# Narrow-block path on the Vector engine in the expert loop, and a new transpose order when gathered rows are turned

A Trainium2 kernel in raw Bass, reviewed for correctness before it was run.

## The reference

~~~python
import numpy as np
import jax
import jax.numpy as jnp
def _softmax(x, axis=-1):
    return jax.nn.softmax(x, axis=axis)
def _gelu(x):
    return jax.nn.gelu(x, approximate=True)
def _silu(x):
    return jax.nn.silu(x)
def _sigmoid(x):
    return jax.nn.sigmoid(x)
def _layernorm(x, axis=-1, eps=1e-05):
    m = jnp.mean(x, axis=axis, keepdims=True)
    v = jnp.var(x, axis=axis, keepdims=True)
    return (x - m) / jnp.sqrt(v + eps)
def _scatter_add(tgt, idx, src, axis=0):
    return tgt.at[idx].add(src)
def _segment_sum(src, seg, n):
    return jax.ops.segment_sum(src, seg, n)
kernel_name = 'mk_perceiver_d1_seqx_r2_3056ba'
def setup_inputs(seed: int=0):
    np.random.seed(seed)
    _w = jnp.asarray
    def _rec_inputs():
        import jax
        import jax.numpy as jnp
        _rk = jax.random.key(seed)
        x = -0.0003929 + 0.9999 * jax.random.normal(jax.random.fold_in(_rk, 1), (8, 64, 512), jnp.float32)
        _lenS = 64 - jax.random.randint(jax.random.fold_in(_rk, 7), (8,), 0, max(1, 64 // 4) + 1, jnp.int32)
        _lenS2 = 1601 - jax.random.randint(jax.random.fold_in(_rk, 8), (8,), 0, max(1, 1601 // 4) + 1, jnp.int32)
        _ctx_768P = jax.random.normal(jax.random.fold_in(_rk, 11), (8, 16, 384), jnp.float32)
        _ctx_768c = jax.random.dirichlet(jax.random.fold_in(_rk, 511), 0.3 * jnp.ones((16,), jnp.float32), (8, 1601))
        _ctx_768t = jnp.einsum('bsk,bkd->bsd', _ctx_768c, _ctx_768P)
        _ctx_768t = _ctx_768t * jax.lax.rsqrt(jnp.mean(jnp.square(_ctx_768t)) + 1e-12) * 0.953939
        ctx_768 = 2.09791e-05 + 1.00001 * (_ctx_768t + 0.3 * jax.random.normal(jax.random.fold_in(_rk, 611), (8, 1601, 384), jnp.float32))
        return (x, ctx_768)
    x, ctx_768 = _rec_inputs()
    def _L0_xattn_setup():
        import jax, jax.numpy as jnp
        import numpy as np
        QUERY_DIM = 512
        KEY_DIM = 384
        NUM_HEADS = 16
        HEAD_DIM = QUERY_DIM // NUM_HEADS
        SCALE = HEAD_DIM ** (-0.5)
        key = jax.random.key(seed)
        ks = jax.random.split(key, 11)
        B, Nq, Nk = (4, 2048, 512)
        s_q = QUERY_DIM ** (-0.5)
        s_k = KEY_DIM ** (-0.5)
        return {'query': jax.random.normal(ks[0], (B, Nq, QUERY_DIM), jnp.float32), 'key': jax.random.normal(ks[1], (B, Nk, KEY_DIM), jnp.float32), 'value': jax.random.normal(ks[2], (B, Nk, KEY_DIM), jnp.float32), 'Wq': jax.random.normal(ks[3], (QUERY_DIM, QUERY_DIM), jnp.float32) * s_q, 'bq': jnp.zeros((QUERY_DIM,), jnp.float32), 'Wk': jax.random.normal(ks[4], (KEY_DIM, QUERY_DIM), jnp.float32) * s_k, 'bk': jnp.zeros((QUERY_DIM,), jnp.float32), 'Wv': jax.random.normal(ks[5], (KEY_DIM, QUERY_DIM), jnp.float32) * s_k, 'bv': jnp.zeros((QUERY_DIM,), jnp.float32), 'Wo': jax.random.normal(ks[6], (QUERY_DIM, QUERY_DIM), jnp.float32) * s_q, 'bo': jnp.zeros((QUERY_DIM,), jnp.float32)}
    _L0_xattn_all = _L0_xattn_setup()
    _L0_xattn_in = {k: v for k, v in _L0_xattn_all.items() if k in ('Wq', 'bq', 'Wk', 'bk', 'Wv', 'bv', 'Wo', 'bo')}
    del _L0_xattn_all
    def _L0_attn_setup():
        import jax, jax.numpy as jnp
        import numpy as np
        import math
        B, T, D = (4, 1024, 512)
        H = 16
        HD = D // H
        LAT = 128
        ROPE = 32
        EPS = 1e-06
        def rms_norm(x, g):
            rms = jnp.sqrt(jnp.mean(x * x, axis=-1, keepdims=True) + EPS)
            return g * (x / rms)
        key = jax.random.key(seed)
        ks = jax.random.split(key, 7)
        s = lambda fan_in: 1.0 / math.sqrt(fan_in)
        x = jax.random.normal(ks[0], (B, T, D), dtype=jnp.float32)
        Wq = jax.random.normal(ks[1], (D, D), dtype=jnp.float32) * s(D)
        Wkv = jax.random.normal(ks[2], (D, LAT), dtype=jnp.float32) * s(D)
        Wk = jax.random.normal(ks[3], (LAT, H * ROPE), dtype=jnp.float32) * s(LAT)
        Wv = jax.random.normal(ks[4], (LAT, H * (HD - ROPE)), dtype=jnp.float32) * s(LAT)
        Wo = jax.random.normal(ks[5], (D, D), dtype=jnp.float32) * s(D)
        q_g = jnp.ones((HD,), dtype=jnp.float32)
        k_g = jnp.ones((ROPE,), dtype=jnp.float32)
        return {'x': x, 'Wq': Wq, 'Wkv': Wkv, 'Wk': Wk, 'Wv': Wv, 'Wo': Wo, 'q_g': q_g, 'k_g': k_g}
    _L0_attn_all = _L0_attn_setup()
    _L0_attn_in = {k: v for k, v in _L0_attn_all.items() if k in ('Wq', 'Wkv', 'Wk', 'Wv', 'Wo', 'q_g', 'k_g')}
    del _L0_attn_all
    def _L0_ffn_setup():
        import jax, jax.numpy as jnp
        import numpy as np
        NEG_INF = -1e+30
        def _moe_forward(x, router_w, router_b, w1, b1, w2, b2, top_k=2):
            B, S, D = x.shape
            E = router_w.shape[1]
            logits = jnp.einsum('bsd,de->bse', x, router_w) + router_b
            top_vals, top_idx = jax.lax.top_k(logits, top_k)
            keep = jax.nn.one_hot(top_idx, E, dtype=logits.dtype).sum(-2) > 0
            sparse_logits = jnp.where(keep, logits, NEG_INF)
            gating = jax.nn.softmax(sparse_logits, axis=-1)
            xf = x.reshape(-1, D)
            gf = gating.reshape(-1, E)
            h = jax.nn.relu(jnp.einsum('td,edh->eth', xf, w1) + b1[:, None, :])
            y = jnp.einsum('eth,ehd->etd', h, w2) + b2[:, None, :]
            out = jnp.einsum('etd,te->td', y, gf)
            return out.reshape(B, S, D)
        key = jax.random.key(seed)
        ks = jax.random.split(key, 5)
        B, S, D, E, H = (2, 1024, 512, 8, 2048)
        scale = 0.02
        return {'x': jax.random.normal(ks[0], (B, S, D), dtype=jnp.float32), 'router_w': jax.random.normal(ks[1], (D, E), dtype=jnp.float32) * scale, 'router_b': jnp.zeros((E,), dtype=jnp.float32), 'w1': jax.random.normal(ks[2], (E, D, H), dtype=jnp.float32) * scale, 'b1': jnp.zeros((E, H), dtype=jnp.float32), 'w2': jax.random.normal(ks[3], (E, H, D), dtype=jnp.float32) * scale, 'b2': jnp.zeros((E, D), dtype=jnp.float32)}
    _L0_ffn_all = _L0_ffn_setup()
    _L0_ffn_in = {k: v for k, v in _L0_ffn_all.items() if k in ('router_w', 'router_b', 'w1', 'b1', 'w2', 'b2')}
    del _L0_ffn_all
    return {'x': x, 'ctx_768': ctx_768, 'L0_xattn_Wq': _L0_xattn_in['Wq'], 'L0_xattn_bq': _L0_xattn_in['bq'], 'L0_xattn_Wk': _L0_xattn_in['Wk'], 'L0_xattn_bk': _L0_xattn_in['bk'], 'L0_xattn_Wv': _L0_xattn_in['Wv'], 'L0_xattn_bv': _L0_xattn_in['bv'], 'L0_xattn_Wo': _L0_xattn_in['Wo'], 'L0_xattn_bo': _L0_xattn_in['bo'], 'L0_attn_Wq': _L0_attn_in['Wq'], 'L0_attn_Wkv': _L0_attn_in['Wkv'], 'L0_attn_Wk': _L0_attn_in['Wk'], 'L0_attn_Wv': _L0_attn_in['Wv'], 'L0_attn_Wo': _L0_attn_in['Wo'], 'L0_attn_q_g': _L0_attn_in['q_g'], 'L0_attn_k_g': _L0_attn_in['k_g'], 'L0_ffn_router_w': _L0_ffn_in['router_w'], 'L0_ffn_router_b': _L0_ffn_in['router_b'], 'L0_ffn_w1': _L0_ffn_in['w1'], 'L0_ffn_b1': _L0_ffn_in['b1'], 'L0_ffn_w2': _L0_ffn_in['w2'], 'L0_ffn_b2': _L0_ffn_in['b2']}
def reference(x, ctx_768, L0_xattn_Wq, L0_xattn_bq, L0_xattn_Wk, L0_xattn_bk, L0_xattn_Wv, L0_xattn_bv, L0_xattn_Wo, L0_xattn_bo, L0_attn_Wq, L0_attn_Wkv, L0_attn_Wk, L0_attn_Wv, L0_attn_Wo, L0_attn_q_g, L0_attn_k_g, L0_ffn_router_w, L0_ffn_router_b, L0_ffn_w1, L0_ffn_b1, L0_ffn_w2, L0_ffn_b2):
    import jax
    import jax.numpy as jnp
    def _L0_xattn_ref(query, key, value, Wq, bq, Wk, bk, Wv, bv, Wo, bo):
        import jax, jax.numpy as jnp
        import numpy as np
        QUERY_DIM = 512
        KEY_DIM = 384
        NUM_HEADS = 16
        HEAD_DIM = QUERY_DIM // NUM_HEADS
        SCALE = HEAD_DIM ** (-0.5)
        B, Nq, _ = query.shape
        Nk = key.shape[1]
        q = (query @ Wq + bq).reshape(B, Nq, NUM_HEADS, HEAD_DIM).transpose(0, 2, 1, 3)
        k = (key @ Wk + bk).reshape(B, Nk, NUM_HEADS, HEAD_DIM).transpose(0, 2, 1, 3)
        v = (value @ Wv + bv).reshape(B, Nk, NUM_HEADS, HEAD_DIM).transpose(0, 2, 1, 3)
        attn = jnp.einsum('bhqd,bhkd->bhqk', q, k) * SCALE
        attn = jax.nn.softmax(attn, axis=-1)
        out = jnp.einsum('bhqk,bhkd->bhqd', attn, v)
        out = out.transpose(0, 2, 1, 3).reshape(B, Nq, QUERY_DIM)
        return out @ Wo + bo
    def _L0_attn_ref(x, Wq, Wkv, Wk, Wv, Wo, q_g, k_g):
        import jax, jax.numpy as jnp
        import numpy as np
        import math
        B, T, D = (4, 1024, 512)
        H = 16
        HD = D // H
        LAT = 128
        ROPE = 32
        EPS = 1e-06
        def rms_norm(x, g):
            rms = jnp.sqrt(jnp.mean(x * x, axis=-1, keepdims=True) + EPS)
            return g * (x / rms)
        b, t, d = x.shape
        q = (x @ Wq).reshape(b, t, H, HD).transpose(0, 2, 1, 3)
        q = rms_norm(q, q_g)
        kv = x @ Wkv
        k = (kv @ Wk).reshape(b, t, H, ROPE).transpose(0, 2, 1, 3)
        k = rms_norm(k, k_g)
        v_c = (kv @ Wv).reshape(b, t, H, HD - ROPE).transpose(0, 2, 1, 3)
        scores = jnp.einsum('bhtr,bhsr->bhts', q[..., :ROPE], k) / math.sqrt(HD)
        causal = jnp.triu(jnp.ones((t, t), dtype=bool), k=1)
        scores = jnp.where(causal, -jnp.inf, scores)
        probs = jax.nn.softmax(scores, axis=-1)
        out_c = jnp.einsum('bhts,bhsd->bhtd', probs, v_c)
        out = jnp.pad(out_c, ((0, 0), (0, 0), (0, 0), (0, ROPE)))
        out = out.transpose(0, 2, 1, 3).reshape(b, t, d)
        return out @ Wo
    def _L0_ffn_ref(x, router_w, router_b, w1, b1, w2, b2):
        import jax, jax.numpy as jnp
        import numpy as np
        NEG_INF = -1e+30
        def _moe_forward(x, router_w, router_b, w1, b1, w2, b2, top_k=2):
            B, S, D = x.shape
            E = router_w.shape[1]
            logits = jnp.einsum('bsd,de->bse', x, router_w) + router_b
            top_vals, top_idx = jax.lax.top_k(logits, top_k)
            keep = jax.nn.one_hot(top_idx, E, dtype=logits.dtype).sum(-2) > 0
            sparse_logits = jnp.where(keep, logits, NEG_INF)
            gating = jax.nn.softmax(sparse_logits, axis=-1)
            xf = x.reshape(-1, D)
            gf = gating.reshape(-1, E)
            h = jax.nn.relu(jnp.einsum('td,edh->eth', xf, w1) + b1[:, None, :])
            y = jnp.einsum('eth,ehd->etd', h, w2) + b2[:, None, :]
            out = jnp.einsum('etd,te->td', y, gf)
            return out.reshape(B, S, D)
        return _moe_forward(x, router_w, router_b, w1, b1, w2, b2, top_k=2)
    x = x + _L0_xattn_ref(_layernorm(x, axis=-1), ctx_768, ctx_768, L0_xattn_Wq, L0_xattn_bq, L0_xattn_Wk, L0_xattn_bk, L0_xattn_Wv, L0_xattn_bv, L0_xattn_Wo, L0_xattn_bo)
    x = x + _L0_attn_ref(_layernorm(x, axis=-1), L0_attn_Wq, L0_attn_Wkv, L0_attn_Wk, L0_attn_Wv, L0_attn_Wo, L0_attn_q_g, L0_attn_k_g)
    x = x + _L0_ffn_ref(_layernorm(x, axis=-1), L0_ffn_router_w, L0_ffn_router_b, L0_ffn_w1, L0_ffn_b1, L0_ffn_w2, L0_ffn_b2)
    return x
_drawn_inputs = setup_inputs
def setup_inputs(seed=0):
    import zlib
    import numpy as np
    out = dict(_drawn_inputs(seed))
    spreads = {'L0_xattn_bq': (0.0, 0.1),
     'L0_xattn_bk': (0.0, 0.1),
     'L0_xattn_bv': (0.0, 0.1),
     'L0_xattn_bo': (0.0, 0.1),
     'L0_attn_q_g': (1.0, 0.2),
     'L0_attn_k_g': (1.0, 0.2),
     'L0_ffn_router_b': (0.0, 0.1),
     'L0_ffn_b1': (0.0, 0.1),
     'L0_ffn_b2': (0.0, 0.1)}
    factors = {}
    for name, (base, spread) in spreads.items():
        noise = np.random.default_rng([zlib.crc32(name.encode()), seed]).standard_normal(out[name].shape)
        drawn = base * np.exp(spread * noise) if base else spread * noise
        out[name] = jnp.asarray(drawn.astype(out[name].dtype))
    for name, factor in factors.items():
        out[name] = (out[name] * factor).astype(out[name].dtype)
    return out
~~~

## The kernel before

This version passed the check below.

Parts that the change does not touch are left out, as marked.

~~~python
from contextlib import ExitStack
import concourse.bass as bass
from concourse import mybir
ALU = mybir.AluOpType
ACT = mybir.ActivationFunctionType
AX = mybir.AxisListType
F32 = mybir.dt.float32
F32R = mybir.dt.float32r
U32 = mybir.dt.uint32
I32 = mybir.dt.int32
P = 128
BANK = 512
LN_EPS = 1e-5
def kernel_body(nc, x, ctx_t, wq, bq_t, wk, bk_t, wv, bv_t, wo, bo, router_w, router_b,
                                w1, b1_t, w2, b2, out):
    B, NQ, D = x.shape
    DC, NK = ctx_t.shape[1:]
    T = B * NQ
    TT = T // P
    KD = D // P
    KC = DC // P
    HEADS, HD = 16, D // 16
    HPG = P // HD
    GROUPS = HEADS // HPG
    STEPS = HEADS // 2
    SCALE = float(HD) ** -0.5
    E, _, HID = w1.shape
    KT = (NK + P - 1) // P
    KLAST = NK - (KT - 1) * P
    CHUNK_TILES = [3, 3, 3, 4]
    CHUNKS = len(CHUNK_TILES)
    TILE0 = [sum(CHUNK_TILES[:c]) for c in range(CHUNKS)]
    KEY0 = [P * t for t in TILE0]
    KEYS = [min(NK, KEY0[c] + P * CHUNK_TILES[c]) - KEY0[c] for c in range(CHUNKS)]
    KEYS_EVEN = [n + n % 2 for n in KEYS]
    NKE = NK + NK % 2
    NK_PAD = -(-NK // 16) * 16
    KEYS_PAD = -(-max(KEYS_EVEN) // 16) * 16
    HALF = P // 2
    assert sum(CHUNK_TILES) == KT and max(KEYS_EVEN) <= BANK and T == BANK and D == BANK
    FULL = CHUNKS - 1
    assert len(set(KEYS[:FULL])) == 1
    UNITS = [2 + n for n in CHUNK_TILES]
    UNIT0 = [sum(UNITS[:c]) for c in range(CHUNKS)]
    HALF_UNITS = sum(UNITS)
    BATCH_UNITS = 2 * HALF_UNITS
    PROJ_BANKS = 3
    assert HALF_UNITS % PROJ_BANKS == 0
    HG = HID // (4 * P)
    HT = HID // P
    HIGH_LANES, CROSS_LANES, LOW_LANES = slice(0, E), slice(32, 32 + E), slice(64, 64 + E)
    LANES = 64 + E
    TOP_K = 2
    REST = P // 4
    BLOCK = P + REST
    ROWS = (P, REST)
    BT = len(ROWS)
    MOST = -(-T // BLOCK)
    assert TT == D // P
    MAX_BLOCKS = (TOP_K * T + (E - 1) * (BLOCK - 1)) // BLOCK + 1
    TABLE = MAX_BLOCKS + 1
    q_dram = nc.dram_tensor("q_scratch", (D, T), F32, kind="Internal").ap()
    rinv_dram = nc.dram_tensor("rinv_scratch", (2 * STEPS, NQ), F32, kind="Internal").ap()
    xn_dram = nc.dram_tensor("xn_scratch", (T, D), F32, kind="Internal").ap()
# ... lines 65 to 68 left out
    with ExitStack() as stack:
        def sb(name, shape, dt, where=stack):
            return where.enter_context(nc.sbuf_tensor(name, shape, dt))
        def sem(name):
            return stack.enter_context(nc.semaphore(name))
        ps = stack.enter_context(nc.psum_tensor("ps", [P, 8, BANK], F32))
        SCORE_BANK, PROJ_BANK, PV_BANK = 0, 4, 7
# ... lines 76 to 101 left out
        LOW = 4 * (2 * KT * D + STEPS * NKE + 2 * KT * P + NK_PAD + 2 * STEPS * P + STEPS * NQ)
# ... lines 103 to 175 left out
        gates_mix = place("gates_mix", [LANES, T], F32R, moe)
        place("stage2_rest", [P, 3 * KD - BT - 1, D], F32, moe)
        rw_raw = place("rw_raw", [P, KD, E], F32, moe)
        rw_hi = place("rw_hi", [P, KD, E], F32R, moe)
# ... lines 180 to 184 left out
        before = place("before", [P, P], F32, moe)
        slot_no = place("slot_no", [P, BLOCK], F32, moe)
        b1_cur = sb("b1_cur", [P, 1, HT], F32, moe)
        token_no = sb("token_no", [P, TT], F32, moe)
# ... lines 189 to 191 left out
        others = sb("others", [P, TT, E], F32, moe)
        idx_next = sb("idx_next", [P, BT], U32, moe)
        idx_cur = sb("idx_cur", [P, BT], U32, moe)
        gate_next = sb("gate_next", [P, BT], F32, moe)
        gate_cur = sb("gate_cur", [P, BT], F32, moe)
        key_raw = sb("key_raw", [P, 1, TT], F32, moe)
        key_wrap = sb("key_wrap", [P, 1, TT], F32, moe)
# ... lines 199 to 218 left out
        PAD = E // 2
# ... lines 220 to 227 left out
        left2 = sb("left2", [P, TABLE], F32, moe)
        narrow = sb("narrow", [P, TABLE], I32, moe)
        table_f = sb("table_f", [P, TABLE + 1], F32, moe)
        table = sb("table", [P, TABLE + 1], I32, moe)
        moe.close()
        x_loaded = [sem(f"x_loaded{t}") for t in range(TT)]
# ... lines 234 to 265 left out
        lanes_cleared, b2_high, b2_split, b2_product = sem("lanes_cleared"), sem("b2_high"), sem("b2_split"), sem("b2_product")
        narrow_ready = sem("narrow_ready")
        counts_product, table_ready, keep_ready = sem("counts_product"), sem("table_ready"), sem("keep_ready")
        ranks_product = sem("ranks_product")
        xn_stored, rows_moved = sem("xn_stored"), sem("rows_moved")
        idx_product, idx_ready, xg_turned = sem("idx_product"), sem("idx_ready"), sem("xg_turned")
        rows_cleared = sem("rows_cleared")
        w1_high, w1_split, w2_high, w2_split = sem("w1_high"), sem("w1_split"), sem("w2_high"), sem("w2_split")
# ... lines 274 to 276 left out
        h_high, h_split = sem("h_high"), sem("h_split")
        y_product, y_summed, y_turned = sem("y_product"), sem("y_summed"), sem("y_turned")
        y_taken = [sem(f"y_taken{i}") for i in range(BT)]
        def job_no(b, s):
            return CHUNKS + STEPS * b + s
        KEY_UNITS = [0, 1]
# ... lines 283 to 290 left out
        PIECES = 2
        PIECE = 4 // PIECES
        LAST_UNITS = BATCH_UNITS * B
        TILES_BEFORE = 3
        FOLD_BANK = PROJ_BANK
        assert TILES_BEFORE * P <= (B - 1) * NQ and TT == TILES_BEFORE + 1
        EARLY = 3
# ... lines 298 to 307 left out
        def x1_bank(t):
            return PROJ_BANK + t if t < TILES_BEFORE else t - TILES_BEFORE
        def hidden_bank(c):
            return 6 + c % 2
        HIDDEN_AHEAD = 2
        FOUND = slice(480, 480 + 4 * BT)
# ... lines 314 to 329 left out
        def _(sp):
            def load_ctx(b, c, slot):
                n = KEYS[c]
                sp.dma_start(ctx_raw[slot][:, :, 0:n],
                             ctx_view[b, :, :, KEY0[c]:KEY0[c] + n] if isinstance(b, int) else
                             ctx_view[bass.ds(b, 1), :, :, KEY0[c]:KEY0[c] + n].rearrange("o p c n -> (o p) c n")
                             ).then_inc(ctx_loaded[slot], 16)
            def load_queries(b):
                for half in range(2):
                    sp.dma_start(q_both[half * HALF:(half + 1) * HALF],
                                 q_dram.rearrange("(s p) t -> p s t", p=HALF)[:, :, bass.ds(b * NQ, NQ)]
                                 ).then_inc(q_loaded, 16)
            for t in range(TT):
# ... lines 343 to 384 left out
            batch(0, False, True)
            with sp.Fori(1, B - 1) as b:
                batch(b, False)
            batch(B - 1, True)
# ... lines 389 to 398 left out
            def load_w1(e, g, slot):
                cols = slice(g * BANK, (g + 1) * BANK)
                src = w1_view[e, :, :, cols] if isinstance(e, int) else \
                    w1_view[bass.ds(e, 1), :, :, cols].rearrange("o p k h -> (o p) k h")
                sp.dma_start(w_raw[slot][:, 0], src).then_inc(w1_loaded[slot], 16)
            def load_w2(e, g, slot):
                src = w2_view[e, g] if isinstance(e, int) else \
                    w2_view[bass.ds(e, 1), g].rearrange("o p j d -> (o p) j d")
                sp.dma_start(w_raw[slot][:, 1], src).then_inc(w2_loaded[slot], 16)
            load_w1(0, 0, 0)
# ... lines 409 to 414 left out
            sp.wait_ge(table_ready, 1)
            blocks = sp.value_load(table[0:1, TABLE:TABLE + 1], min_val=1, max_val=MAX_BLOCKS)
            with sp.Fori(0, blocks) as b:
                expert = sp.value_load(table[0:1, bass.ds(b, 1)], min_val=0, max_val=E - 1)
                expert_next = sp.value_load(table[0:1, bass.ds(b + 1, 1)], min_val=0, max_val=E - 1)
                for g in range(HG):
                    owner_next = expert if g + 2 < HG else expert_next
                    sp.wait_ge(w1_split, pieces_done(b, g, PIECES - 1))
                    load_w1(owner_next, (g + 2) % HG, g % 2)
# ... lines 424 to 427 left out
        def _(pool):
# ... lines 429 to 482 left out
            def normalise(b):
                tokens = slice(b * NQ, (b + 1) * NQ) if isinstance(b, int) else bass.ds(b * NQ, NQ)
                pool.wait_ge(pv_taken, b + 2)
                pool.wait_ge(rinv_loaded, 64 * (b + 1))
# ... lines 487 to 501 left out
            batch(0, False, True)
            with pool.Fori(1, B - 1) as b:
                batch(b, False)
            batch(B - 1, True)
# ... lines 506 to 535 left out
            nc.gpsimd.tensor_tensor(rw_lo[:], rw_raw[:], rw_hi[:].bitcast(F32), ALU.subtract).then_inc(rw_split, 1)
            nc.gpsimd.iota(slot_no[:], pattern=[[1, BLOCK]], base=0, channel_multiplier=0,
                           allow_small_or_imprecise_dtypes=True).then_inc(numbers_ready, 1)
            nc.gpsimd.iota(block_no[:], pattern=[[1, TABLE]], base=0, channel_multiplier=0,
# ... lines 540 to 552 left out
            def gather_rows(b, moved):
                pool.wait_ge(xn_stored, 16)
                pool.wait_ge(idx_ready, b + 1)
                pool.reg_add(moved, moved, 32)
                for u in range(BT):
                    nc.gpsimd.indirect_dma_start(xg_raw[0:ROWS[u], u, :], None, xn_dram,
                                                 bass.IndirectOffsetOnAxis(idx_next[0:ROWS[u], u:u + 1], 0),
                                                 bounds_check=T - 1).then_inc(rows_moved, 16)
            def add_rows(b, moved, all_moved):
                pool.wait_ge(gate_set, b + 1)
                pool.wait_ge(rows_moved, moved)
                for u in range(BT):
                    pool.wait_ge(y_taken[u], y_taken_by(b + 1))
                    if u == 0:
                        pool.reg_add(all_moved, all_moved, 64)
                    else:
                        pool.reg_add(moved, moved, 32)
                    nc.gpsimd.indirect_dma_start(out_flat, bass.IndirectOffsetOnAxis(idx_cur[0:ROWS[u], u:u + 1], 0),
                                                 y_gated[0:ROWS[u], u, :], None, bounds_check=T - 1, compute_op=ALU.add).then_inc(rows_moved, 16)
            pool.wait_ge(xn_ready, 2 * TT)
            nc.gpsimd.dma_start(out_rows, acc[:]).then_inc(rows_moved, 16)
            nc.gpsimd.memset(gates_mix[:].bitcast(F32), 0.0).then_inc(lanes_cleared, 1)
            pool.wait_ge(rows_moved, 16)
            pool.wait_ge(y_summed, TT)
            nc.gpsimd.dma_start(out_rows, acc[:], accum_op=ALU.add).then_inc(rows_moved, 16)
            pool.wait_ge(table_ready, 1)
            blocks = pool.value_load(table[0:1, TABLE:TABLE + 1], min_val=1, max_val=MAX_BLOCKS)
            moved, all_moved = pool.alloc_register("moved"), pool.alloc_register("all_moved")
            pool.reg_mov(moved, 32)
            pool.reg_mov(all_moved, 32)
            with pool.Fori(0, blocks) as b:
                pool.wait_ge(xg_turned, 2 * b + 2)
                gather_rows(b + 1, moved)
                add_rows(b, moved, all_moved)
            for i in range(2):
                pool.wait_ge(w1_loaded[i], 16 * (HG // 2 * blocks + 1))
                pool.wait_ge(w2_loaded[i], 16 * (HG // 2 * blocks + 1))
            pool.wait_ge(rows_moved, all_moved)
        @block.scalar
        def _(act):
# ... lines 593 to 672 left out
            step(0, 0, None)
            with act.Fori(0, B - 1) as b:
                for s in range(1, STEPS):
                    step(b, s, (b, s - 1))
# ... lines 677 to 723 left out
            act.wait_ge(table_ready, 1)
            blocks = act.value_load(table[0:1, TABLE:TABLE + 1], min_val=1, max_val=MAX_BLOCKS)
            def gathered_high(b):
                for half in range(2):
                    act.wait_ge(xg_turned, 2 * b + half + 1)
                    nc.scalar.copy(xg_mix[:, 2 * half:2 * half + 2, 0, :],
                                   ps[:, 4 + half, 0:2 * BLOCK].rearrange("p (k s) -> p k s", k=2)).then_inc(xg_high, 1)
            def low_term(b, c):
                act.wait_ge(h_ready, HT * b + c + 1)
                nc.scalar.activation(h_part[:, c % 2, :], ps[:, hidden_bank(c), BLOCK:2 * BLOCK], ACT.Identity,
                                     bias=b1_cur[:, 0, c:c + 1]).then_inc(h_parted, 1)
            def relu_high(b, c):
                act.wait_ge(h_summed, HIDDEN_AHEAD + HT * b + c + 1)
                nc.scalar.activation(h_mix[:, c % 4, 0, :], h_sum[:, c % 4, :], ACT.Relu).then_inc(h_high, 1)
            def weight_high(b, c):
                g, i = c // 4, c % 4
# ... lines 740 to 743 left out
            def gate_rows(b):
                act.wait_ge(gate_set, b + 1)
                act.wait_ge(rows_moved, rows_moved_by(b))
                for u in range(BT):
                    act.wait_ge(y_turned, BT * b + u + 1)
                    nc.scalar.activation(y_gated[0:ROWS[u], u, :], ps[0:ROWS[u], u, :], ACT.Identity,
                                         scale=gate_cur[0:ROWS[u], u:u + 1]).then_inc(y_taken[u], 1)
            def take_bias_product(t):
                act.wait_ge(b2_product, t + 1)
                nc.scalar.copy(acc[:, t, :], ps[:, t, :]).then_inc(y_summed, 1)
            gathered_high(0)
            act.wait_ge(rows_moved, 16)
            act.wait_ge(b1_set, 1)
            for c in range(HIDDEN_AHEAD):
# ... lines 758 to 760 left out
                relu_high(0, c)
            with act.Fori(0, blocks) as b:
                for c in range(HIDDEN_AHEAD, HT):
                    low_term(b, c)
# ... lines 765 to 779 left out
        def _(dve):
# ... lines 781 to 829 left out
            dve.wait_ge(pv_taken, 1)
            dve.sem_inc(pv_free, 1)
            dve.wait_ge(tables_ready, 3)
            dve.wait_ge(zeroed, 9)
# ... lines 834 to 890 left out
            def tokens_of(b):
                return slice(b * NQ, (b + 1) * NQ) if isinstance(b, int) else bass.ds(b * NQ, NQ)
            def normalise_last():
                b = B - 1
# ... lines 895 to 923 left out
            def softmax(b, s, before, last=False):
                n = STEPS * b + s
                for c in range(CHUNKS):
                    dve.wait_ge(scores_ready, CHUNKS * n + c + 1)
                    part = nc.vector.tensor_reduce(mx[:, c:c + 1], ps[:, SCORE_BANK + c, 0:KEYS[c]], AX.X, ALU.max)
                part.then_inc(part_max, 1)
                dve.wait_ge(part_max, n + 1)
                nc.vector.tensor_reduce(negmax[:], mx[:], AX.X, ALU.max, negate=True).then_inc(negmax_ready, 1)
                if before is not None:
                    take_context(*before, alone=last and s > CHUNKS)
# ... lines 934 to 959 left out
            softmax(0, 0, None)
            with dve.Fori(0, B - 1) as b:
                for s in range(1, STEPS):
                    softmax(b, s, (b, s - 1))
# ... lines 964 to 1011 left out
            for t in range(TT):
                last = nc.vector.max(top[:, t, :], logits[:, t, :])
            step(last)
            nc.vector.tensor_scalar(negtop[:], top[:, :, 0], -1.0, None, ALU.mult).then_inc(negtop_ready, 1)
# ... lines 1016 to 1052 left out
                dve.wait_ge(key_set, 3 * b + 2)
                nc.vector.tensor_tensor(key_cur[:], key_raw[:], key_wrap[:], ALU.add).then_inc(key_set, 1)
                dve.wait_ge(key_set, 3 * b + 3)
                for t in range(TT):
                    last = nc.vector.tensor_scalar(sel[:, t, :], slot_no[:], key_cur[:, 0, t:t + 1], None, ALU.is_equal)
                last.then_inc(sel_ready, 1)
            def take_rows(b):
                dve.wait_ge(idx_product, b + 1)
                for u in range(BT):
                    n = ROWS[u]
                    found = ps[0:n, 5, FOUND].rearrange("p (u i) -> p u i", i=4)[:, u:u + 1, :]
                    nc.vector.tensor_copy(idx_next[0:n, u:u + 1], found[:, :, 0])
                    last = nc.vector.tensor_reduce(gate_next[0:n, u:u + 1], found[:, :, 1:3], AX.X, ALU.add)
                last.then_inc(idx_ready, 1)
            def rows_in_use(b):
                dve.wait_ge(idx_ready, b + 1)
                for u in range(BT):
                    dve.wait_ge(y_taken[u], y_taken_by(b))
                dve.wait_ge(rows_moved, 64 * b + 32)
                nc.vector.tensor_copy(idx_cur[:], idx_next[:])
                nc.vector.tensor_copy(gate_cur[:], gate_next[:]).then_inc(gate_set, 1)
            def gathered_low(b):
                for half in range(2):
                    dve.wait_ge(xg_high, 2 * b + half + 1)
                    nc.vector.tensor_tensor(xg_mix[:, 2 * half:2 * half + 2, 1, :],
                                            ps[:, 4 + half, 0:2 * BLOCK].rearrange("p (k s) -> p k s", k=2),
                                            xg_mix[:, 2 * half:2 * half + 2, 0, :].bitcast(F32), ALU.subtract
                                            ).then_inc(xg_low, 1)
            def take_bias(expert):
                nc.vector.tensor_copy(b1_cur[:], b1_sb[:, expert, :]).then_inc(b1_set, 1)
            def sum_hidden(b, c):
                dve.wait_ge(h_parted, HT * b + c + 1)
                nc.vector.tensor_tensor(h_sum[:, c % 4, :], ps[:, hidden_bank(c), 0:BLOCK], h_part[:, c % 2, :],
                                        ALU.add).then_inc(h_summed, 1)
            def relu_low(b, c):
                dve.wait_ge(h_high, HT * b + c + 1)
                nc.vector.scalar_tensor_tensor(out=h_mix[:, c % 4, 1, :], in0=h_sum[:, c % 4, :], scalar=0.0,
                                               in1=h_mix[:, c % 4, 0, :].bitcast(F32), op0=ALU.max,
                                               op1=ALU.subtract).then_inc(h_split, 1)
            def weight_low(b, c):
                g, i = c // 4, c % 4
                if i < 2:
                    w1_low_piece(g + 1, i, b)
                else:
                    w2_low_piece(g + 1, i - 2, b)
            def sum_outputs(b):
                for m in range(KD):
                    dve.wait_ge(y_product, KD * b + m + 1)
                    nc.vector.tensor_reduce(yt[:, m, :], ps[:, m, 0:2 * BLOCK].rearrange("p (i s) -> p s i", i=2),
                                            AX.X, ALU.add).then_inc(y_summed, 1)
            dve.wait_ge(rows_cleared, 2)
            dve.sem_inc(h_summed, HIDDEN_AHEAD)
            for u in range(BT):
                dve.sem_inc(y_taken[u], 1)
            select(0, rank_e[:, 0:1, :], 0.0, gates_e[:, 0, :, :])
            w1_low_piece(0, 1)
            dve.wait_ge(gates_high, 2)
            nc.vector.tensor_tensor(gates_mix[LOW_LANES, :], ps[0:E, 3, :], gates_mix[HIGH_LANES, :].bitcast(F32),
                                    ALU.subtract).then_inc(gates_split, 1)
            dve.wait_ge(counts_product, 1)
            step(nc.vector.tensor_copy(count_sb[:], ps[:, 6, 0:E]))
            count = count_sb[:]
            step(nc.vector.tensor_scalar(some[:], count, 0.0, None, ALU.is_gt))
            step(nc.vector.memset(some[:, 0:1], 1.0))
            for i in range(1, MOST):
                step(nc.vector.scalar_tensor_tensor(out=sums[0][:, PAD:], in0=count, scalar=float(i * BLOCK),
                                                    in1=some[:] if i == 1 else sums[0][:, PAD:], op0=ALU.is_gt, op1=ALU.add))
            for i in range(3):
# ... lines 1121 to 1126 left out
            step(nc.vector.tensor_tensor(past[:], blocks_to, numbers, ALU.is_le))
            nc.vector.tensor_tensor(past_n[:], past[:], blocks_of, ALU.mult)
            step(nc.vector.tensor_reduce(owner[:], past[:], AX.X, ALU.add))
            nc.vector.tensor_scalar(table_f[:, 0:TABLE], owner[:], float(E - 1), None, ALU.min)
            step(nc.vector.tensor_copy(table_f[:, TABLE:TABLE + 1], sums[3][:, PAD + E - 1:PAD + E]))
            nc.vector.tensor_copy(table[:], table_f[:]).then_inc(table_ready, 1)
            step(nc.vector.tensor_reduce(start[:], past_n[:], AX.X, ALU.add))
            step(nc.vector.tensor_tensor(start2[:], block_no[:], start[:], ALU.subtract))
            step(nc.vector.tensor_scalar(base[:], start2[:], float(BLOCK), None, ALU.mult))
            step(nc.vector.tensor_tensor(past[:], owner[:].rearrange("p (b o) -> p b o", o=1).broadcast_to([P, TABLE, E]),
                                         expert_no[:].rearrange("p (o e) -> p o e", o=1).broadcast_to([P, TABLE, E]),
                                         ALU.is_equal))
            step(nc.vector.tensor_tensor(past_n[:], past[:],
                                         count.rearrange("p (o e) -> p o e", o=1).broadcast_to([P, TABLE, E]), ALU.mult))
            step(nc.vector.tensor_reduce(left[:], past_n[:], AX.X, ALU.add))
            step(nc.vector.tensor_tensor(left2[:], left[:], base[:], ALU.subtract))
            nc.vector.tensor_scalar(narrow[:], left2[:], float(P), None, ALU.is_le).then_inc(narrow_ready, 1)
            take_bias(slice(0, 1))
            gathered_low(0)
            sum_hidden(0, 0)
            w2_low_piece(0, 0)
            relu_low(0, 0)
            sum_hidden(0, 1)
            w2_low_piece(0, 1)
            relu_low(0, 1)
            take_rows(0)
            dve.wait_ge(table_ready, 1)
            blocks = dve.value_load(table[0:1, TABLE:TABLE + 1], min_val=1, max_val=MAX_BLOCKS)
            for piece in range(PIECES):
                w1_low_piece(1, piece)
            with dve.Fori(0, blocks) as b:
                expert_next = dve.value_load(table[0:1, bass.ds(b + 1, 1)], min_val=0, max_val=E - 1)
                for c in range(HIDDEN_AHEAD, HT):
                    sum_hidden(b, c)
                    if c == HT - 1:
                        relu_low(b, c)
                        gathered_low(b + 1)
                    weight_low(b, c)
                    if c < HT - 1:
                        relu_low(b, c)
                    if c == 3:
                        select(b + 1, rank_e[:, bass.ds(expert_next, 1), :], base[:, bass.ds(b + 1, 1)],
                               gates_e[:, bass.ds(expert_next, 1), :, :].rearrange("p o t i -> p (o t) i"))
                    if c == 7:
                        rows_in_use(b)
                        dve.wait_ge(gate_set, b + 1)
                        take_rows(b + 1)
                take_bias(bass.ds(expert_next, 1))
                sum_outputs(b)
                for c in range(HIDDEN_AHEAD):
                    sum_hidden(b + 1, c)
                    weight_low(b + 1, c)
                    relu_low(b + 1, c)
        @block.tensor
        def _(pe):
            pe.wait_ge(ident_ready, 1)
            pe.wait_ge(psum_zeroed, 1)
            for t in range(TT):
                pe.wait_ge(xn_ready, t + 1)
                for k in range(KD):
                    last = pe.transpose(ps[:, t, k * P:(k + 1) * P], xn0[:, t, k * P:(k + 1) * P], ident[:])
                last.then_inc(xt_ready, 1)
            pe.wait_ge(xt_split, TT)
            for m in range(KD):
                for k in range(KD):
                    if m == 0:
                        pe.wait_ge(wq_split, k // 2 + 1)
                    last = three_pass(pe, ps[:, 4 + m, :], wq_hi[:, k, m * P:(m + 1) * P], wq_lo[:, k, m * P:(m + 1) * P],
                                      xt0_hi[:, k, :], xt0_lo[:, k, :], k == 0, k == KD - 1)
                last.then_inc(q_ready, 1)
            def project(unit, n, bank):
                kind, a, c = unit
                for k in range(KC):
                    if kind == "keys":
                        slot, m, cols = c % 2, KEYS_EVEN[c], slice(a * P, (a + 1) * P)
                        last = three_pass(pe, ps[:, bank, 0:m], wk_hi[:, k, cols], wk_lo[:, k, cols],
                                          ctx_hi[slot][:, k, 0:m], ctx_lo[slot][:, k, 0:m], k == 0, k == KC - 1)
                    else:
                        chunk = max(i for i in range(CHUNKS) if TILE0[i] <= a)
                        slot, r, w = chunk % 2, rows_of(a), D // 2
                        keys = slice((a - TILE0[chunk]) * P, (a - TILE0[chunk]) * P + r)
                        cols = slice(c * w, (c + 1) * w)
                        last = three_pass(pe, ps[0:r, bank, 0:w], ctx_hi[slot][:, k, keys], ctx_lo[slot][:, k, keys],
                                          wv_hi[:, k, cols], wv_lo[:, k, cols], k == 0, k == KC - 1)
# ... lines 1211 to 1291 left out
            step(0, 0, None)
            with pe.Fori(0, B - 1) as b:
                for s in range(1, STEPS):
                    step(b, s, (b, s - 1))
# ... lines 1296 to 1331 left out
                logits_half(half)
                unread(3 - half, 3, wo_hi[:, 0, 0:P], wo_hi[:, 0, :])
            pe.wait_ge(logits_t_ready, 2)
            for t in range(TT):
                last = pe.transpose(ps[:, 0, t * E:(t + 1) * E], logits_t[:, t * P:(t + 1) * P], ident[0:E, 0:E])
            last.then_inc(logits_turned, 1)
            unread(11, 3, wo_hi[:, 0, 0:P], wo_hi[:, 0, :])
            pe.wait_ge(numbers_ready, 6)
            pe.wait_ge(keep_ready, 1)
            pe.matmul(ps[:, 4, 0:TT * E], before[:], keep[:].rearrange("p t e -> p (t e)"), start=True, stop=False)
            for t in range(1, TT):
                last = pe.matmul(ps[:, 4, t * E:TT * E], ones[:], keep[:, 0:TT - t, :].rearrange("p t e -> p (t e)"),
                                 start=False, stop=(t == TT - 1))
            last.then_inc(ranks_product, 1)
            for t in range(TT):
                last = pe.matmul(ps[:, 6, 0:E], ones[:], keep[:, t, :], start=(t == 0), stop=(t == TT - 1))
            last.then_inc(counts_product, 1)
            pe.wait_ge(gates_ready, 1)
            for t in range(TT):
                last = pe.transpose(ps[0:E, 3, t * P:(t + 1) * P], gates[:, t, :], ident[:])
            last.then_inc(gates_turned, 1)
            def find_rows(b):
                pe.wait_ge(sel_ready, b + 1)
                for u in range(BT):
                    for t in range(TT):
                        last = pe.matmul(ps[0:ROWS[u], 5, FOUND.start + 4 * u:FOUND.start + 4 * u + 4],
                                         sel[:, t, u * P:u * P + ROWS[u]], who[:, 0, t, :], start=(t == 0), stop=(t == TT - 1))
                last.then_inc(idx_product, 1)
            def turn_rows(b, moved):
                pe.wait_ge(rows_moved, moved)
                for half in range(2):
                    for k in range(2):
                        for u in range(BT):
                            n, d = ROWS[u], slice((2 * half + k) * P, (2 * half + k + 1) * P)
                            last = pe.transpose(ps[:, 4 + half, k * BLOCK + u * P:k * BLOCK + u * P + n],
                                                xg_raw[0:n, u, d], ident[0:n, 0:n])
                    last.then_inc(xg_turned, 1)
            def doubled(bank, hi, lo, mix, first, end, n):
                both, high = ps[:, bank, 0:2 * BLOCK].rearrange("p (i s) -> p i s", i=2)[:, :, 0:n], ps[:, bank, 0:n]
                pe.matmul(both, hi, mix[:, :, 0:n], start=first, stop=False)
                return pe.matmul(high, lo, mix[:, 0, 0:n], start=False, stop=end)
            def hidden(b, c, n=BLOCK):
                g, i = c // 4, c % 4
                pe.wait_ge(h_summed, HT * b + c + 1)
                cols = slice(i * P, (i + 1) * P)
                for k in range(KD):
                    if i == 0:
                        pe.wait_ge(w1_split, pieces_done(b, g, k // PIECE))
                    if c == 0:
                        pe.wait_ge(xg_low, 2 * b + k // 2 + 1)
                    last = doubled(hidden_bank(c), w_hi[g % 2][:, 0, k, cols], w_lo[g % 2][:, 0, k, cols], xg_mix[:, k, :, :],
                                   k == 0, k == KD - 1, n)
                last.then_inc(h_ready, 1)
            def outputs_by_rows(b, c):
                g, i = c // 4, c % 4
                pe.wait_ge(w2_split, pieces_done(b, g, i // PIECE))
                pe.wait_ge(h_split, HT * b + c + 1)
                if c == 0:
                    pe.wait_ge(y_summed, KD * b + KD)
                    pe.wait_ge(y_taken[0], y_taken_by(b))
                last = three_pass(pe, ps[:, 0, :], h_mix[:, c % 4, 0, 0:P], h_mix[:, c % 4, 1, 0:P], w_hi[g % 2][:, 1, i, :],
                                  w_lo[g % 2][:, 1, i, :], c == 0, c == HT - 1)
                if c == HT - 1:
                    last.then_inc(y_product, KD)
            def outputs(b, c):
                g, i = c // 4, c % 4
                pe.wait_ge(w2_split, pieces_done(b, g, i // PIECE))
                pe.wait_ge(h_split, HT * b + c + 1)
                for m in range(KD):
                    if c == 0:
                        pe.wait_ge(y_summed, KD * b + m + 1)
                        if m < BT:
                            pe.wait_ge(y_taken[m], y_taken_by(b))
                    cols = slice(m * P, (m + 1) * P)
                    last = doubled(m, w_hi[g % 2][:, 1, i, cols], w_lo[g % 2][:, 1, i, cols], h_mix[:, c % 4, :, :],
                                   c == 0, c == HT - 1, BLOCK)
                    if c == HT - 1:
                        last.then_inc(y_product, 1)
            def turn_outputs(b):
                for u in range(BT):
                    for m in range(KD):
                        if u == 0:
                            pe.wait_ge(y_summed, KD * (b + 1) + m + 1)
                        last = pe.transpose(ps[0:ROWS[u], u, m * P:(m + 1) * P], yt[:, m, u * P:u * P + ROWS[u]], ident[:])
                    last.then_inc(y_turned, 1)
            pe.wait_ge(sel_ready, 1)
            for half in range(2):
                for k in range(2):
                    d = slice((2 * half + k) * P, (2 * half + k + 1) * P)
                    for t in range(TT):
                        last = pe.matmul(ps[:, 4 + half, k * BLOCK:(k + 1) * BLOCK], xn[:, t, d], sel[:, t, :].bitcast(F32),
                                         start=(t == 0), stop=(t == TT - 1))
                last.then_inc(xg_turned, 1)
            pe.wait_ge(b2_split, 2)
            pe.wait_ge(gates_split, 1)
# ... lines 1427 to 1432 left out
            pe.wait_ge(table_ready, 1)
            blocks = pe.value_load(table[0:1, TABLE:TABLE + 1], min_val=1, max_val=MAX_BLOCKS)
            pe.wait_ge(narrow_ready, 1)
            def block(b, n):
                for c in range(HT):
# ... lines 1438 to 1442 left out
                    if c == HT - 3:
                        pe.wait_ge(y_taken[0], y_taken_by(b))
                        turn_rows(b + 1, rows_moved_by(b))
                    if n == BLOCK:
                        outputs(b, c)
                    else:
                        outputs_by_rows(b, c)
                hidden(b + 1, 0)
                if n == BLOCK:
                    turn_outputs(b)
                else:
                    pe.wait_ge(y_product, KD * (b + 1))
                    pe.sem_inc(y_turned, BT)
                hidden(b + 1, 1)
            with pe.Fori(0, blocks) as b:
                is_narrow = pe.value_load(narrow[0:1, bass.ds(b, 1)], min_val=0, max_val=1)
                with pe.If(is_narrow > 0):
                    block(b, P)
                with pe.Else():
                    block(b, BLOCK)
_INS = ["x", "ctx_t", "wq", "bq_t", "wk", "bk_t", "wv", "bv_t", "wo", "bo", "router_w", "router_b",
        "w1", "b1_t", "w2", "b2"]
def kernel(**inputs):
    import numpy as _np
    import concourse.bacc as _bacc
    from concourse import mybir as _mybir
    from concourse.bass_utils import run_bass_kernel_spmd as _run
    a = {k: _np.asarray(v) for k, v in inputs.items()}
    def columns(v):
# ... lines 1472 to 1486 left out
    for name in _INS:
        v = _np.ascontiguousarray(laid[name])
        arrays[f"in_{name}_dram"] = v
        args.append(nc.dram_tensor(f"in_{name}_dram", v.shape, _mybir.dt.from_np(v.dtype), kind="ExternalInput").ap())
    args.append(nc.dram_tensor("out_0_dram", a["x"].shape, _mybir.dt.float32, kind="ExternalOutput").ap())
# ... lines 1492 to 1495 left out
~~~

## The change

When the last block of an expert holds at most 128 tokens, the tensor engine already takes a narrow path that yields outputs by rows. This change gives the Vector engine the matching branch. It sums and splits only the first 128 hidden columns and skips the output fold, which the narrow path does not use, keeping the semaphore count with one increment of `KD`. The gathered-row transposes are also regrouped so that those of equal row count run together.

~~~diff
--- before.py
+++ after.py
@@ -1079,16 +1079,16 @@
                                             xg_mix[:, 2 * half:2 * half + 2, 0, :].bitcast(F32), ALU.subtract
                                             ).then_inc(xg_low, 1)
             def take_bias(expert):
                 nc.vector.tensor_copy(b1_cur[:], b1_sb[:, expert, :]).then_inc(b1_set, 1)
-            def sum_hidden(b, c):
+            def sum_hidden(b, c, n=BLOCK):
                 dve.wait_ge(h_parted, HT * b + c + 1)
-                nc.vector.tensor_tensor(h_sum[:, c % 4, :], ps[:, hidden_bank(c), 0:BLOCK], h_part[:, c % 2, :],
+                nc.vector.tensor_tensor(h_sum[:, c % 4, 0:n], ps[:, hidden_bank(c), 0:n], h_part[:, c % 2, 0:n],
                                         ALU.add).then_inc(h_summed, 1)
-            def relu_low(b, c):
+            def relu_low(b, c, n=BLOCK):
                 dve.wait_ge(h_high, HT * b + c + 1)
-                nc.vector.scalar_tensor_tensor(out=h_mix[:, c % 4, 1, :], in0=h_sum[:, c % 4, :], scalar=0.0,
-                                               in1=h_mix[:, c % 4, 0, :].bitcast(F32), op0=ALU.max,
+                nc.vector.scalar_tensor_tensor(out=h_mix[:, c % 4, 1, 0:n], in0=h_sum[:, c % 4, 0:n], scalar=0.0,
+                                               in1=h_mix[:, c % 4, 0, 0:n].bitcast(F32), op0=ALU.max,
                                                op1=ALU.subtract).then_inc(h_split, 1)
             def weight_low(b, c):
                 g, i = c // 4, c % 4
                 if i < 2:
@@ -1153,31 +1153,41 @@
             dve.wait_ge(table_ready, 1)
             blocks = dve.value_load(table[0:1, TABLE:TABLE + 1], min_val=1, max_val=MAX_BLOCKS)
             for piece in range(PIECES):
                 w1_low_piece(1, piece)
-            with dve.Fori(0, blocks) as b:
-                expert_next = dve.value_load(table[0:1, bass.ds(b + 1, 1)], min_val=0, max_val=E - 1)
+            def block_low(b, expert_next, n):
                 for c in range(HIDDEN_AHEAD, HT):
-                    sum_hidden(b, c)
+                    sum_hidden(b, c, n)
                     if c == HT - 1:
-                        relu_low(b, c)
+                        relu_low(b, c, n)
                         gathered_low(b + 1)
                     weight_low(b, c)
                     if c < HT - 1:
-                        relu_low(b, c)
+                        relu_low(b, c, n)
                     if c == 3:
                         select(b + 1, rank_e[:, bass.ds(expert_next, 1), :], base[:, bass.ds(b + 1, 1)],
                                gates_e[:, bass.ds(expert_next, 1), :, :].rearrange("p o t i -> p (o t) i"))
                     if c == 7:
                         rows_in_use(b)
                         dve.wait_ge(gate_set, b + 1)
                         take_rows(b + 1)
                 take_bias(bass.ds(expert_next, 1))
-                sum_outputs(b)
+                if n == BLOCK:
+                    sum_outputs(b)
+                else:
+                    dve.sem_inc(y_summed, KD)
                 for c in range(HIDDEN_AHEAD):
                     sum_hidden(b + 1, c)
                     weight_low(b + 1, c)
                     relu_low(b + 1, c)
+            dve.wait_ge(narrow_ready, 1)
+            with dve.Fori(0, blocks) as b:
+                expert_next = dve.value_load(table[0:1, bass.ds(b + 1, 1)], min_val=0, max_val=E - 1)
+                is_narrow = dve.value_load(narrow[0:1, bass.ds(b, 1)], min_val=0, max_val=1)
+                with dve.If(is_narrow > 0):
+                    block_low(b, expert_next, P)
+                with dve.Else():
+                    block_low(b, expert_next, BLOCK)
         @block.tensor
         def _(pe):
             pe.wait_ge(ident_ready, 1)
             pe.wait_ge(psum_zeroed, 1)
@@ -1358,15 +1368,17 @@
                                          sel[:, t, u * P:u * P + ROWS[u]], who[:, 0, t, :], start=(t == 0), stop=(t == TT - 1))
                 last.then_inc(idx_product, 1)
             def turn_rows(b, moved):
                 pe.wait_ge(rows_moved, moved)
-                for half in range(2):
-                    for k in range(2):
-                        for u in range(BT):
-                            n, d = ROWS[u], slice((2 * half + k) * P, (2 * half + k + 1) * P)
+                for u in range(BT):
+                    n = ROWS[u]
+                    for half in range(2):
+                        for k in range(2):
+                            d = slice((2 * half + k) * P, (2 * half + k + 1) * P)
                             last = pe.transpose(ps[:, 4 + half, k * BLOCK + u * P:k * BLOCK + u * P + n],
                                                 xg_raw[0:n, u, d], ident[0:n, 0:n])
-                    last.then_inc(xg_turned, 1)
+                        if u == BT - 1:
+                            last.then_inc(xg_turned, 1)
             def doubled(bank, hi, lo, mix, first, end, n):
                 both, high = ps[:, bank, 0:2 * BLOCK].rearrange("p (i s) -> p i s", i=2)[:, :, 0:n], ps[:, bank, 0:n]
                 pe.matmul(both, hi, mix[:, :, 0:n], start=first, stop=False)
                 return pe.matmul(high, lo, mix[:, 0, 0:n], start=False, stop=end)
~~~

## The check

The check is the build for the chip, then a run in the instruction-level simulator with its race detector on. The run must end, and the outputs must be finite and agree with the reference within bounds. The ways it can end:

A. it passes
B. a data race: two accesses to the same memory (SBUF, PSUM or DRAM) that nothing orders, a PSUM bank conflict among them
C. a semaphore race: a wait that different increments can meet, or an increment or clear that is not ordered with a wait and can change what the wait sees
D. deadlock or hang: instructions wait on each other for ever, whether the build finds the cycle, the simulator stops, or the run times out
E. NaN or inf turns up in an output or on the way
F. wrong values: finite, but they differ from the reference by more than the check allows
G. a read of memory that was never written or still holds another tile's data, or an access out of bounds
H. the build refuses the kernel: no space, an operand or instruction that the hardware rules do not allow, or a check of the builder such as low-precision accumulation
I. the chip stops the program with an error

## The review, before the run

**`y_summed` counts.** ACT's `take_bias_product` brings it to TT = KD = 4. Each block then adds 4, either as four `sum_outputs` increments or as `dve.sem_inc(y_summed, KD)`. Block b waits for `KD * b + KD` (narrow) or `KD * b + m + 1` (wide). `turn_outputs` waits for `KD * (b + 1) + m + 1`. The totals agree for any mix of blocks.

**The increment no longer waits for `y_product`.** DVE reaches it only after `sum_hidden(b, 15)`. That needs PE's `hidden(b, 15)`, which follows `outputs_by_rows(b, 0)` and its wait. ACT's four initial increments are therefore ordered before it. Pool's `wait_ge(y_summed, TT)` also comes first, because `rows_in_use` needs `rows_moved` at 32, and the second 16 of that comes from the DMA issued after Pool's wait. An early sequencer increment would still release nothing wrong.

**Banks 0 to 3.** In a narrow block DVE no longer reads them.
- Bank 0 is rewritten only after `y_taken[0]`, when ACT has read it.
- A following wide block also waits for `y_taken[1]` before writing bank 1.
- Banks 2 and 3 were last read before a `y_summed` wait that PE has already passed.
- `yt` is read only after wide blocks, which fill it.

**`y_product`.** Narrow still adds KD. PE waits for it itself before `pe.sem_inc(y_turned, BT)`. A later wide `sum_outputs` waits above that base.

**Orders that the dropped wait might have carried.**
- `sum_hidden(b + 1, 0)` needs `hidden(b + 1, 0)`, which PE issues after all outputs of b. `h_mix` slots are therefore free when rewritten.
- `w1_low_piece` for the next block overwrites group 3's slot, and `hidden(b, 15)` is finished by then.
- W2 pieces start at c = 2, after `hidden(b + 1, 2)`.
- `take_bias` follows `h_parted` for c = 15, so ACT is done with `b1_cur`.

**Widths.** PE's narrow hidden products write 0:P of both halves, and DVE adds 0:P. `outputs_by_rows` reads only `h_mix[..., 0:P]`. The c = 0, 1 lead-in for b + 1 stays at BLOCK on both engines, so the next block may be wide.

**Branch.** `narrow_ready` is waited for before the loop. Both engines read the same `narrow[b]`, and b stays within TABLE. PE already uses If/Else around waits of this kind. Dynamic slices inside a DVE If are new, which leaves a small build risk.

**`turn_rows`.** `xg_turned` still rises twice per block. The first rise comes after both u and both k are in bank 4, the second after bank 5. When ACT reads bank 4, the transposes of `turn_rows` still to come write only bank 5. Pool regathers only after both rises. The FOUND columns of bank 5 were read before `idx_ready`, which the gather needs.

**Least trusted: the tail of `h_sum`.** ACT was not narrowed. `relu_high` still reads `h_sum[:, c % 4, :]`, all 160 columns, while narrow `sum_hidden` writes 128. Slots 0 and 1 are written in full in the lead-in. If block 0 is narrow (expert 0 has at most 128 tokens, against a mean of 1024/8 = 128), slots 2 and 3 are read at columns 128:160 before this tensor has written them.

The result goes to `h_mix[:, c % 4, 0, 128:160]`, which neither narrow `relu_low` nor PE reads, so the output is unharmed. A failure needs those bytes to be NaN or the simulator to object. The expert-stage tensors appear to be laid over memory that the attention stage filled with finite fp32, including about 134 KB in `LOW` alone. The allocation of `h_sum` is not shown, so this is not closed by a line. Later stale tails in slots 0 and 1 come from earlier finite sums.

**Numerics.** The used columns get the same operations as before.

Chances: A 84%, B 2%, C 2%, D 1%, E 4%, F 1%, G 4%, H 2%, I 0%.

Forecast: A

## The result

The version read memory that it had not written, or went out of bounds.

~~~text
RuntimeError: Attempt to read data for sbuf tensor h_sum (id: 64) accessed memory that's potentially conflicting with
  - v_mix (line 71, 
~~~

## The repair

A later version passed the same check. Against the failing version:

~~~diff
--- before.py
+++ after.py
@@ -540,18 +540,19 @@
                            allow_small_or_imprecise_dtypes=True).then_inc(numbers_ready, 1)
             nc.gpsimd.affine_select(out=before[:], in_=ones[:], compare_op=ALU.is_gt, fill=0.0, base=0,
                                     pattern=[[1, P]], channel_multiplier=-1).then_inc(numbers_ready, 1)
             nc.gpsimd.iota(token_no[:], pattern=[[P, TT]], base=0, channel_multiplier=1,
                            allow_small_or_imprecise_dtypes=True).then_inc(numbers_ready, 1)
             nc.gpsimd.iota(from_end[:], pattern=[[P, TT]], base=1 - T, channel_multiplier=1,
                            allow_small_or_imprecise_dtypes=True).then_inc(numbers_ready, 1)
             nc.gpsimd.memset(gate_next[:], 0.0).then_inc(rows_cleared, 1)
             nc.gpsimd.memset(idx_next[:].bitcast(F32), 0.0).then_inc(rows_cleared, 1)
+            nc.gpsimd.memset(h_sum[:, :, P:BLOCK], 0.0).then_inc(rows_cleared, 1)
             pool.wait_ge(numbers_ready, 6)
             for i in (0, 3):
                 last = nc.gpsimd.tensor_copy(who[:, 0, :, i], token_no[:])
             last.then_inc(numbers_ready, 1)
             def gather_rows(b, moved):
                 pool.wait_ge(xn_stored, 16)
                 pool.wait_ge(idx_ready, b + 1)
                 pool.reg_add(moved, moved, 32)
                 for u in range(BT):
@@ -1094,19 +1095,19 @@
                 if i < 2:
                     w1_low_piece(g + 1, i, b)
                 else:
                     w2_low_piece(g + 1, i - 2, b)
             def sum_outputs(b):
                 for m in range(KD):
                     dve.wait_ge(y_product, KD * b + m + 1)
                     nc.vector.tensor_reduce(yt[:, m, :], ps[:, m, 0:2 * BLOCK].rearrange("p (i s) -> p s i", i=2),
                                             AX.X, ALU.add).then_inc(y_summed, 1)
-            dve.wait_ge(rows_cleared, 2)
+            dve.wait_ge(rows_cleared, 3)
             dve.sem_inc(h_summed, HIDDEN_AHEAD)
             for u in range(BT):
                 dve.sem_inc(y_taken[u], 1)
             select(0, rank_e[:, 0:1, :], 0.0, gates_e[:, 0, :, :])
             w1_low_piece(0, 1)
             dve.wait_ge(gates_high, 2)
             nc.vector.tensor_tensor(gates_mix[LOW_LANES, :], ps[0:E, 3, :], gates_mix[HIGH_LANES, :].bitcast(F32),
                                     ALU.subtract).then_inc(gates_split, 1)
             dve.wait_ge(counts_product, 1)
~~~

## Which parts matter

Each of these was run through the same check:

- only the part of the repair at lines 549 to 549 (from `pool.wait_ge(numbers_ready, 6)`) of the failing version: passed the check
- only the part of the repair at lines 1103 to 1103 (from `dve.wait_ge(rows_cleared, 2)`) of the failing version: deadlocked ("DeadlockException: Deadlock detected! / simulate(): machine quiescent with 40 timeline(s) still parked — deadlock: /   core 0 I-1449: parked on SemWait { wait: SyncWait { sync_type: semaphore, id: 192, ant_name: Some("table_ready"), wait_mode: sem_ge_imm, wait_value: Some(1), wait_reg: None }, receive_overhead_ns: 4 }")

## Why

The cause is a write that was narrowed while one of its readers stayed wide. The change makes DVE's narrow branch call `sum_hidden(b, c, n)` with `n = P`, so it writes `h_sum[:, c % 4, 0:n]`, columns 0 to 127. ACT's `relu_high` is unchanged and reads `h_sum[:, c % 4, :]`, all `BLOCK` = 128 + 32 = 160 columns. In the version before, the same DVE line wrote all 160.

`h_sum` has four slots, chosen by `c % 4`. The lead-in before the loop calls `sum_hidden(0, 0)` and `sum_hidden(0, 1)` with the default width, so slots 0 and 1 are written in full. Slots 2 and 3 are first written in trip 0 of the loop, at c = 2 and c = 3. If block 0 takes the narrow branch, their columns 128 to 159 have not been written when `relu_high` reads them. The loop's `relu_high` calls are among the lines left out, but the function's full-width read is printed.

The tool names the pair: `h_sum` was read, and the memory was "potentially conflicting with" `v_mix`. At least some bytes of the tail still counted as `v_mix`'s, because nothing had written them through `h_sum`. The message is cut off and names no instruction, column or trip. The narrow `relu_low` reads only `0:n`, which leaves `relu_high` as the reader. Had block 0 been wide, it would have filled slots 2 and 3, so the failure implies that block 0 was narrow in this run.

The line of the repair that removes the fault is `nc.gpsimd.memset(h_sum[:, :, P:BLOCK], 0.0).then_inc(rows_cleared, 1)`. It writes columns 128 to 159 of all four slots, which covers the missing ones in slots 2 and 3. Run alone, it passed. It cures the unwritten read without narrowing it. ACT still computes 32 columns that a narrow block does not use, now from zeros or from earlier sums.

Raising `dve.wait_ge(rows_cleared, 2)` to 3 does not remove the fault. Run alone it deadlocked. The two existing memsets raise `rows_cleared` to 2 and nothing gives a third increment. In DVE's code that wait stands before `nc.vector.tensor_copy(table[:], table_f[:]).then_inc(table_ready, 1)`. DVE therefore stops first, and the engines that wait on `table_ready`, among them the parked I-1449, never go on.

Together with the memset, the raised wait holds DVE until the clear is done, before DVE writes slots 0 and 1 over the same columns. The run with the memset alone passed the race detector without it. Whether some other chain orders the two, or the check does not need one, is not settled here.

The new `turn_rows` order, the DVE `If` and the `y_summed` increment are untouched by the repair and passed with it. None of them is the fault itself, though the `If` is what selects the narrowed write.

## On a chip

Probably only the checker objects. By the code shown, the stale tail goes to `h_mix[:, c % 4, 0, 128:160]`, which a narrow block never uses: `outputs_by_rows` and the narrow `relu_low` read only the first 128 columns, and a wide block rewrites the tail first. This rests on the code with some ACT lines left out; no chip run is shown.

## The review in hindsight

The review found the fault and named it as the least trusted place: `relu_high` reads 160 columns, narrow `sum_hidden` writes 128, and slots 2 and 3 are exposed if block 0 is narrow. It then gave G 4% and forecast A.

The step that went wrong is "The expert-stage tensors appear to be laid over memory that the attention stage filled with finite fp32". Finite leftovers were counted in favour of a pass. But if `h_sum` lies over an earlier tensor, its unwritten columns still belong to that tensor, and the simulator refuses such a read whatever the value. Neither layout gave ground for a pass: memory never written holds NaN, and reused memory is refused, as it was in this run.

"so the output is unharmed" was true as far as the code shows, but it answered the question of wrong values and not that of an illegal read. No line shown wrote `h_sum` columns 128 to 159 of slots 2 and 3 before trip 0. The review said itself that the point was "not closed by a line", and that called for a far higher G, given that its own estimate of 128 tokens per expert put a narrow first block well within reach.

## What to carry to other kernels

When a change narrows a write, list every reader of that buffer on every engine and compare widths; a reader left wide takes in columns that may never have been written. Check the first trip for each slot of a rotating buffer, since a full-width lead-in may cover only some of them. That the result is unused, or that the leftover data is finite, does not make the read pass: here bytes that still belonged to an earlier tensor were refused. Where a wait is raised for a new increment, the two must go in together, for the raised wait alone deadlocked here.
